# Recurrence stage: per-head key and query row buffers for the log-decay matmuls, with smaller x and ctx load rings

A Trainium2 kernel in raw Bass, reviewed for correctness before it was run.

## The reference

~~~python
import numpy as np
import jax
import jax.numpy as jnp
def _softmax(x, axis=-1):
    return jax.nn.softmax(x, axis=axis)
def _gelu(x):
    return jax.nn.gelu(x, approximate=True)
def _silu(x):
    return jax.nn.silu(x)
def _sigmoid(x):
    return jax.nn.sigmoid(x)
def _layernorm(x, axis=-1, eps=1e-05):
    m = jnp.mean(x, axis=axis, keepdims=True)
    v = jnp.var(x, axis=axis, keepdims=True)
    return (x - m) / jnp.sqrt(v + eps)
def _scatter_add(tgt, idx, src, axis=0):
    return tgt.at[idx].add(src)
def _segment_sum(src, seg, n):
    return jax.ops.segment_sum(src, seg, n)
kernel_name = 'mk_xattn_ffn_d1_seqx_r2_1e09b0'
def setup_inputs(seed: int=0):
    np.random.seed(seed)
    _w = jnp.asarray
    def _rec_inputs():
        import jax
        import jax.numpy as jnp
        _rk = jax.random.key(seed)
        x = -0.0005207 + 1.001 * jax.random.normal(jax.random.fold_in(_rk, 1), (32, 512, 512), jnp.float32)
        _lenS = 512 - jax.random.randint(jax.random.fold_in(_rk, 7), (32,), 0, max(1, 512 // 4) + 1, jnp.int32)
        _lenS2 = 512 - jax.random.randint(jax.random.fold_in(_rk, 8), (32,), 0, max(1, 512 // 4) + 1, jnp.int32)
        _ctx_1024P = jax.random.normal(jax.random.fold_in(_rk, 11), (32, 16, 512), jnp.float32)
        _ctx_1024c = jax.random.dirichlet(jax.random.fold_in(_rk, 511), 0.3 * jnp.ones((16,), jnp.float32), (32, 512))
        _ctx_1024t = jnp.einsum('bsk,bkd->bsd', _ctx_1024c, _ctx_1024P)
        _ctx_1024t = _ctx_1024t * jax.lax.rsqrt(jnp.mean(jnp.square(_ctx_1024t)) + 1e-12) * 0.953939
        ctx_1024 = -0.000514642 + 1.00011 * (_ctx_1024t + 0.3 * jax.random.normal(jax.random.fold_in(_rk, 611), (32, 512, 512), jnp.float32))
        return (x, ctx_1024)
    x, ctx_1024 = _rec_inputs()
    def _L0_xattn_setup():
        import jax, jax.numpy as jnp
        import numpy as np
        B, S, E, NH = (1, 1024, 512, 8)
        DH = E // NH
        EPS = 1e-06
        LN_EPS = 1e-05
        key = jax.random.key(seed)
        ks = jax.random.split(key, 8)
        q = jax.random.normal(ks[0], (B, S, E), dtype=jnp.float32)
        k = jax.random.normal(ks[1], (B, S, E), dtype=jnp.float32)
        v = jax.random.normal(ks[2], (B, S, E), dtype=jnp.float32)
        scale = 1.0 / np.sqrt(3 * E)
        igate_w = jax.random.normal(ks[3], (NH, 3 * E), dtype=jnp.float32) * scale
        igate_b = jax.random.normal(ks[4], (NH,), dtype=jnp.float32) * 0.1
        fgate_w = jax.random.normal(ks[5], (NH, 3 * E), dtype=jnp.float32) * scale
        fgate_b = jnp.linspace(3.0, 6.0, NH, dtype=jnp.float32)
        out_w = 1.0 + 0.1 * jax.random.normal(ks[6], (E,), dtype=jnp.float32)
        return {'q': q, 'k': k, 'v': v, 'igate_w': igate_w, 'igate_b': igate_b, 'fgate_w': fgate_w, 'fgate_b': fgate_b, 'out_w': out_w}
    _L0_xattn_all = _L0_xattn_setup()
    _L0_xattn_in = {k: v for k, v in _L0_xattn_all.items() if k in ('igate_w', 'igate_b', 'fgate_w', 'fgate_b', 'out_w')}
    del _L0_xattn_all
    def _L0_ffn_setup():
        import jax, jax.numpy as jnp
        import numpy as np
        S, B, D, H, DH = (2048, 8, 512, 16, 64)
        def _forward(x, Wg, Wq, bq, Wkv, bkv, Wo, bo, ln_g, ln_b):
            s_len, bsz, d_model = x.shape
            n_head, _, d_head = Wq.shape
            cap = s_len // n_head
            scale = 1.0 / d_head ** 0.5
            h = jnp.transpose(x, (1, 0, 2))
            t = h
            probs = jax.nn.softmax(h @ Wg, axis=-1)
            scores = jnp.transpose(probs, (0, 2, 1))
            _, idx = jax.lax.top_k(scores, cap)
            idx = jnp.sort(idx, axis=-1)
            hg = jnp.take_along_axis(h[:, None, :, :], idx[..., None], axis=2)
            hg = jnp.transpose(hg, (1, 0, 2, 3))
            q = jnp.einsum('hbcd,hde->hbce', hg, Wq) + bq[:, None, None, :]
            kv = jnp.einsum('hbcd,hde->hbce', hg, Wkv) + bkv[:, None, None, :]
            k, v = jnp.split(kv, 2, axis=-1)
            att = jnp.einsum('hbid,hbjd->hbij', q, k) * scale
            p = jax.nn.softmax(att, axis=1)
            av = jnp.einsum('hbij,hbjd->hbid', p, v)
            ao = jnp.einsum('hbid,hde->hbie', av, Wo) + bo
            tok = jnp.transpose(idx, (1, 0, 2))
            b_ids = jnp.arange(bsz)[None, :, None]
            outs = jnp.zeros_like(t).at[b_ids, tok].add(ao)
            y = t + outs
            mu = jnp.mean(y, axis=-1, keepdims=True)
            var = jnp.var(y, axis=-1, keepdims=True)
            yn = (y - mu) * jax.lax.rsqrt(var + 1e-05) * ln_g + ln_b
            return jnp.transpose(yn, (1, 0, 2))
        key = jax.random.key(seed)
        ks = jax.random.split(key, 6)
        s = 0.02
        return {'x': jax.random.normal(ks[0], (S, B, D), jnp.float32), 'attn_mask': jnp.zeros((S, S), jnp.bool_), 'Wg': jax.random.normal(ks[1], (D, H), jnp.float32) * s, 'Wq': jax.random.normal(ks[2], (H, D, DH), jnp.float32) * s, 'bq': jnp.zeros((H, DH), jnp.float32), 'Wkv': jax.random.normal(ks[3], (H, D, 2 * DH), jnp.float32) * s, 'bkv': jnp.zeros((H, 2 * DH), jnp.float32), 'Wo': jax.random.normal(ks[4], (H, DH, D), jnp.float32) * s, 'bo': jnp.zeros((D,), jnp.float32), 'ln_g': jnp.ones((D,), jnp.float32), 'ln_b': jnp.zeros((D,), jnp.float32)}
    _L0_ffn_all = _L0_ffn_setup()
    _L0_ffn_in = {k: v for k, v in _L0_ffn_all.items() if k in ('attn_mask', 'Wg', 'Wq', 'bq', 'Wkv', 'bkv', 'Wo', 'bo', 'ln_g', 'ln_b')}
    del _L0_ffn_all
    return {'x': x, 'ctx_1024': ctx_1024, 'L0_xattn_igate_w': _L0_xattn_in['igate_w'], 'L0_xattn_igate_b': _L0_xattn_in['igate_b'], 'L0_xattn_fgate_w': _L0_xattn_in['fgate_w'], 'L0_xattn_fgate_b': _L0_xattn_in['fgate_b'], 'L0_xattn_out_w': _L0_xattn_in['out_w'], 'L0_ffn_attn_mask': _L0_ffn_in['attn_mask'], 'L0_ffn_Wg': _L0_ffn_in['Wg'], 'L0_ffn_Wq': _L0_ffn_in['Wq'], 'L0_ffn_bq': _L0_ffn_in['bq'], 'L0_ffn_Wkv': _L0_ffn_in['Wkv'], 'L0_ffn_bkv': _L0_ffn_in['bkv'], 'L0_ffn_Wo': _L0_ffn_in['Wo'], 'L0_ffn_bo': _L0_ffn_in['bo'], 'L0_ffn_ln_g': _L0_ffn_in['ln_g'], 'L0_ffn_ln_b': _L0_ffn_in['ln_b']}
def reference(x, ctx_1024, L0_xattn_igate_w, L0_xattn_igate_b, L0_xattn_fgate_w, L0_xattn_fgate_b, L0_xattn_out_w, L0_ffn_attn_mask, L0_ffn_Wg, L0_ffn_Wq, L0_ffn_bq, L0_ffn_Wkv, L0_ffn_bkv, L0_ffn_Wo, L0_ffn_bo, L0_ffn_ln_g, L0_ffn_ln_b):
    import jax
    import jax.numpy as jnp
    def _L0_xattn_ref(q, k, v, igate_w, igate_b, fgate_w, fgate_b, out_w):
        import jax, jax.numpy as jnp
        import numpy as np
        B, S, E, NH = (1, 1024, 512, 8)
        DH = E // NH
        EPS = 1e-06
        LN_EPS = 1e-05
        Bq, Sq, Eq = q.shape
        nh = igate_b.shape[0]
        dh = Eq // nh
        gi = jnp.concatenate([q, k, v], axis=-1)
        ig = (gi @ igate_w.T + igate_b).transpose(0, 2, 1)
        fg = (gi @ fgate_w.T + fgate_b).transpose(0, 2, 1)
        qh = q.reshape(Bq, Sq, nh, dh).transpose(0, 2, 1, 3)
        kh = k.reshape(Bq, Sq, nh, dh).transpose(0, 2, 1, 3)
        vh = v.reshape(Bq, Sq, nh, dh).transpose(0, 2, 1, 3)
        log_f = jax.nn.log_sigmoid(fg)
        cs = jnp.cumsum(log_f, axis=-1)
        diff = cs[..., :, None] - cs[..., None, :]
        mask = jnp.tril(jnp.ones((Sq, Sq), dtype=bool))
        log_fg_mat = jnp.where(mask, diff, -jnp.inf)
        log_D = log_fg_mat + ig[..., None, :]
        max_log_D = jnp.max(log_D, axis=-1, keepdims=True)
        D = jnp.exp(log_D - max_log_D)
        qk = jnp.einsum('bhsd,bhtd->bhst', qh, kh) / jnp.sqrt(jnp.float32(dh))
        C = qk * D
        normalizer = jnp.maximum(jnp.abs(C.sum(-1, keepdims=True)), jnp.exp(-max_log_D))
        h = jnp.einsum('bhst,bhtd->bhsd', C / (normalizer + EPS), vh)
        mean = h.mean(-1, keepdims=True)
        var = ((h - mean) ** 2).mean(-1, keepdims=True)
        hn = (h - mean) / jnp.sqrt(var + LN_EPS)
        hn = hn * out_w.reshape(nh, dh)[None, :, None, :]
        return hn.transpose(0, 2, 1, 3).reshape(Bq, Sq, Eq)
    def _L0_ffn_ref(x, attn_mask, Wg, Wq, bq, Wkv, bkv, Wo, bo, ln_g, ln_b):
        import jax, jax.numpy as jnp
        import numpy as np
        S, B, D, H, DH = (2048, 8, 512, 16, 64)
        def _forward(x, Wg, Wq, bq, Wkv, bkv, Wo, bo, ln_g, ln_b):
            s_len, bsz, d_model = x.shape
            n_head, _, d_head = Wq.shape
            cap = s_len // n_head
            scale = 1.0 / d_head ** 0.5
            h = jnp.transpose(x, (1, 0, 2))
            t = h
            probs = jax.nn.softmax(h @ Wg, axis=-1)
            scores = jnp.transpose(probs, (0, 2, 1))
            _, idx = jax.lax.top_k(scores, cap)
            idx = jnp.sort(idx, axis=-1)
            hg = jnp.take_along_axis(h[:, None, :, :], idx[..., None], axis=2)
            hg = jnp.transpose(hg, (1, 0, 2, 3))
            q = jnp.einsum('hbcd,hde->hbce', hg, Wq) + bq[:, None, None, :]
            kv = jnp.einsum('hbcd,hde->hbce', hg, Wkv) + bkv[:, None, None, :]
            k, v = jnp.split(kv, 2, axis=-1)
            att = jnp.einsum('hbid,hbjd->hbij', q, k) * scale
            p = jax.nn.softmax(att, axis=1)
            av = jnp.einsum('hbij,hbjd->hbid', p, v)
            ao = jnp.einsum('hbid,hde->hbie', av, Wo) + bo
            tok = jnp.transpose(idx, (1, 0, 2))
            b_ids = jnp.arange(bsz)[None, :, None]
            outs = jnp.zeros_like(t).at[b_ids, tok].add(ao)
            y = t + outs
            mu = jnp.mean(y, axis=-1, keepdims=True)
            var = jnp.var(y, axis=-1, keepdims=True)
            yn = (y - mu) * jax.lax.rsqrt(var + 1e-05) * ln_g + ln_b
            return jnp.transpose(yn, (1, 0, 2))
        return _forward(x, Wg, Wq, bq, Wkv, bkv, Wo, bo, ln_g, ln_b)
    x = x + _L0_xattn_ref(_layernorm(x, axis=-1), ctx_1024, ctx_1024, L0_xattn_igate_w, L0_xattn_igate_b, L0_xattn_fgate_w, L0_xattn_fgate_b, L0_xattn_out_w)
    x = x + _L0_ffn_ref(_layernorm(x, axis=-1), L0_ffn_attn_mask, L0_ffn_Wg, L0_ffn_Wq, L0_ffn_bq, L0_ffn_Wkv, L0_ffn_bkv, L0_ffn_Wo, L0_ffn_bo, L0_ffn_ln_g, L0_ffn_ln_b)
    return x
_drawn_inputs = setup_inputs
def setup_inputs(seed=0):
    import zlib
    import numpy as np
    out = dict(_drawn_inputs(seed))
    spreads = {'L0_ffn_bq': (0.0, 2.0),
     'L0_ffn_bkv': (0.0, 2.0),
     'L0_ffn_bo': (0.0, 0.1),
     'L0_ffn_ln_g': (1.0, 0.2),
     'L0_ffn_ln_b': (0.0, 0.1)}
    factors = {'L0_xattn_igate_b': 64.0, 'L0_ffn_Wq': 8.0, 'L0_ffn_Wkv': 8.0, 'L0_ffn_Wo': 8.0}
    for name, (base, spread) in spreads.items():
        noise = np.random.default_rng([zlib.crc32(name.encode()), seed]).standard_normal(out[name].shape)
        drawn = base * np.exp(spread * noise) if base else spread * noise
        out[name] = jnp.asarray(drawn.astype(out[name].dtype))
    for name, factor in factors.items():
        out[name] = (out[name] * factor).astype(out[name].dtype)
    return out
~~~

## The kernel before

This version passed the check below.

Parts that the change does not touch are left out, as marked.

~~~python
from contextlib import ExitStack
import concourse.bass as bass
from concourse import mybir
ALU = mybir.AluOpType
ACT = mybir.ActivationFunctionType
AX = mybir.AxisListType
F32 = mybir.dt.float32
BF16 = mybir.dt.bfloat16
P = 128
MASKED = -1.0e30
LOWEST = -3.0e38
LN_EPS = 1e-5
DEN_EPS = 1e-6
class Rings:
    def __init__(self, steps, chunks):
        self.steps, self.chunks = steps, chunks
        self.transposed, self.small = {}, {}
        for g in steps:
            for kind, G in (("ctx", g + 8), ("hat", g + 8), ("x1", g - 3)):
                if 0 <= G < chunks:
                    self.transposed[kind, G] = len(self.transposed) + 1
            for slot in range(3):
                key = self.gate_key(g, slot)
                if key is not None:
                    self.small[key] = len(self.small) + 1
    def gate_key(self, g, slot):
        kind = (("gates", "columns", "logits"), ("cumsum", "g_rows", None), ("m_columns", None, None),
                ("rows", "router", None))[g % 4][slot]
        n = {"router": g // 4 - 1, "logits": g // 4 - 2}.get(kind, g // 4 + 1)
        return (kind, n) if kind and 0 <= n < self.chunks // 4 else None
def inner(G):
    return G - G // 4
def outer(G):
    return G + 1 - (G + 1) // 4
def log_at(G, kind):
    base = 3 * G - (G + 3) // 4
    if G % 4:
        return base + 1 + ("inter", 0, 1).index(kind)
    return base + 1 + kind
def after(eng, sem, value):
    if value > 0:
        eng.wait_ge(sem, value)
def recurrence_stage(nc, scope, nb, args, x1_dram, keep):
    x, ctx, consts, gate_w, gate_b, out_w, wg = args
    logits_all, rstd_all, moments = keep
    S, E = x.shape[1:]
    NC, KC, NH = S // P, E // P, 8
    DH = E // NH
    V = DH + 1
    NE = logits_all.shape[2]
    NG = 2 * NH
    GC = NG + NH
    CHUNKS = nb * NC
    AHEAD, BEHIND = 13, 5
    XR, CR, TR, HR, VR, NR = 20, 14, 9, 3, 3, 4
    steps = range(-AHEAD, CHUNKS + BEHIND)
    order = Rings(steps, CHUNKS)
    def sb(name, shape, dt=F32):
        return scope.enter_context(nc.sbuf_tensor("rec_" + name, shape, dt))
    def psum(name):
        return scope.enter_context(nc.psum_tensor("rec_" + name, [P, 4 * P], F32))
    def sem(name):
        return scope.enter_context(nc.semaphore("rec_" + name))
    xr = sb("x_ring", [P, XR, E])
    cin = sb("ctx_ring", [P, CR, E])
    xh = sb("x_hat", [P, HR, E])
    qt = sb("q_t", [P, TR, KC, P])
    kt = sb("k_t", [P, TR, KC, P])
    v1 = sb("v_one", [P, VR, NH, V])
    kw = sb("k_weighted", [P, 2, NH, DH])
    dmat = [sb(f"d{e}", [P, KC, P]) for e in range(2)]
    cmat = [sb(f"c{e}", [P, KC, P]) for e in range(2)]
    em = [sb(f"em{i}", [P, KC, P]) for i in range(2)]
    qe = [sb(f"q_inter{i}", [P, KC, P]) for i in range(2)]
    num = sb("num", [P, NR, NH, V])
    sq = sb("squares", [P, NH, DH])
    hn = [sb(f"hn{i}", [P, NH, DH]) for i in range(2)]
    state = sb("state", [P, KC, V])
    decayed = sb("decayed", [P, KC, V])
# ... lines 80 to 84 left out
    mask_bf = sb("mask_bf", [P, KC, P], BF16)
    sel_g = sb("sel_g", [P, 2, KC, P], BF16)
    sel_m = sb("sel_m", [P, 2, KC, P], BF16)
    sel_q = sb("sel_q", [P, 2, KC, P], BF16)
    gw_in = sb("gate_w_in", [P, 3, KC, NG])
    gq = sb("gate_q", [P, KC, 32])
    gk = sb("gate_k", [P, KC, 32])
    gbias = sb("gate_bias", [P, 1])
    w8 = sb("out_w8", [P, E])
    wr = sb("router_w", [P, KC, NE])
    wrc = sb("router_centred", [P, KC, 32])
    lsb = sb("logit_rows", [P, P])
    mean_w = sb("mean_w", [P, P])
    mhalf = sb("minus_half", [P, NH])
    deps = sb("den_eps", [P, 1])
    leps = sb("ln_eps", [P, 1])
    gsb = sb("gate_rows", [P, P])
    gates = [sb(f"gates{p}", [P, NC, 32]) for p in range(2)]
    absf = sb("abs_f", [P, NC, NH])
    lnf = sb("ln_f", [P, NC, NH])
    negf = sb("neg_f", [P, NC, NH])
    logf = sb("log_f", [P, NC, NH])
    cums = sb("cums", [P, NC, NH])
    gm = sb("gm", [P, 2, NC, NH])
    rest1 = sb("rest1", [P, 2, NC, NH])
    mrow = sb("m_rows", [NH, S])
    floor = sb("floor", [NH, S])
    exarg = sb("ex_arg", [P, 2, NC, NH])
    ex = [sb(f"ex{p}", [P, 2, NC, NH]) for p in range(2)]
    rin = sb("rows_in", [P, NC, 2, 4, NH], BF16)
    rows = [sb(f"rows{p}", [P, S], BF16) for p in range(2)]
    xstat = sb("x_stat", [P, 2, 6])
    xagg = sb("x_agg", [P, 4, 2])
    xve = sb("x_ve", [P, 2])
    xrn = sb("x_rn", [P, 4, 2])
    ystat = sb("y_stat", [P, 2, 6])
    yve = sb("y_ve", [P, NC])
    dab = sb("den_abs", [P, 2, NH])
    den = sb("den", [P, 2, NH])
    dsq = sb("den_sq", [P, 2, NH])
    ssum = sb("ssum", [P, 2, NH])
    harg = sb("harg", [P, 2, NH])
    hrs = sb("hrs", [P, 2, NH])
    l_ps = psum("l_ps")
    s_ps = [psum(f"s_ps{e}") for e in range(2)]
    o_ps = [psum(f"o_ps{e}") for e in range(2)]
    u_ps = psum("u_ps")
    tp_ps = psum("tp_ps")
    sm_ps = psum("sm_ps")
    x_in = [sem(f"x_in{i}") for i in range(8)]
    c_in = [sem(f"c_in{i}") for i in range(8)]
    x1_st = [sem(f"x1_st{i}") for i in range(4)]
    const_in, setup, link_s, mean_set, means = sem("const_in"), sem("setup"), sem("setup_link"), sem("mean_set"), sem("means")
    pool_set = sem("pool_set")
    x_link, x_var, x_ve, x_pow, x_rs = sem("x_link"), sem("x_var"), sem("x_ve_done"), sem("x_pow"), sem("x_rs")
    x_hat = sem("x_hat_done")
    tp_full, tp_read = sem("tp_full"), sem("tp_read")
    sm_full, sm_read = sem("sm_full"), sem("sm_read")
    abs_done, exp_done, ln_done, logf_done = sem("abs_done"), sem("exp_done"), sem("ln_done"), sem("logf_done")
    negf_done, negm_done = sem("negf_done"), sem("negm_done")
    part0, rest0, part1, rin_done = sem("part0"), sem("rest0"), sem("part1"), sem("rin_done")
    ex_done = sem("ex_done")
    v1_done, kw_done, qe_done, dec_done = sem("v1_done"), sem("kw_done"), sem("qe_done"), sem("dec_done")
    l_full, l_read, s_full, c_done = sem("l_full"), sem("l_read"), sem("s_full"), sem("c_done")
    o_full, o_read, u_full, st_done = sem("o_full"), sem("o_read"), sem("u_full"), sem("st_done")
    dab_done, den_done, dsq_done, sq_done = sem("dab_done"), sem("den_done"), sem("dsq_done"), sem("sq_done")
    ssum_done, harg_done = sem("ssum_done"), sem("harg_done")
    hrs_done, hn_done, hw_done, x1_done = sem("hrs_done"), sem("hn_done"), sem("hw_done"), sem("x1_done")
    y_link, y_var, y_ve, y_rs = sem("y_link"), sem("y_var"), sem("y_ve_done"), sem("y_rs")
    NLOADS = 9
    def valid(G):
        return 0 <= G < CHUNKS
    def dram_tile(t, G):
        return t[G // NC, G % NC * P:(G % NC + 1) * P, :]
    def small(eng, sig, key, step=0):
        after(eng, sig, order.small[key] + step)
    block = scope.enter_context(nc.Block())
    @block.sync
    def _(sp):
        for dst, src in ((ident[:], consts[0]), (triu[:], consts[1]), (ones[:], consts[2]), (gw_in[:], gate_w),
                         (gbias[:], gate_b), (w8[:], out_w), (wr[:], wg),
                         (kt[:].rearrange("p t k s -> p (t k s)")[:, 0:16 * P], consts[4:20].rearrange("n p f -> p n f")),
                         (qt[:].rearrange("p t k s -> p (t k s)")[:, 0:5 * P], consts[20:25].rearrange("n p f -> p n f"))):
            sp.dma_start(dst, src).then_inc(const_in, 16)
        def load_x(G):
            after(sp, x_var, G - 7)
            if G >= XR:
                sp.wait_ge(x1_st[G % 4], 16 * ((G - XR) // 4 + 1))
                sp.wait_ge(y_var, G - XR + 1)
                sp.wait_ge(tp_full, order.transposed["x1", G - XR])
            sp.dma_start(xr[:, G % XR, :], dram_tile(x, G)).then_inc(x_in[G % 8], 16)
        def load_ctx(G):
            old = G - CR
            if G >= 8:
                sp.wait_ge(tp_full, order.transposed["ctx", G - 8])
            after(sp, v1_done, old + 1)
            if old >= 0:
                sp.wait_ge(kw_done, outer(old))
            sp.dma_start(cin[:, G % CR, :], dram_tile(ctx, G)).then_inc(c_in[G % 8], 16)
        def store(G):
            sp.wait_ge(x1_done, G + 1)
            after(sp, x1_st[G % 4], 16 * (G // 4))
            sp.dma_start(dram_tile(x1_dram, G), xr[:, G % XR, :]).then_inc(x1_st[G % 4], 16)
        for g in steps:
            if valid(g + 13):
                load_x(g + 13)
            if valid(g + 12):
                load_ctx(g + 12)
            if valid(g - 3):
                store(g - 3)
        for i in range(4):
            sp.wait_ge(x1_st[i], 16 * (CHUNKS // 4))
    @block.gpsimd
    def _(pool):
        nc.gpsimd.memset(mean_w[:], 1.0 / E).then_inc(mean_set, 1)
        nc.gpsimd.memset(v1[:], 1.0)
        for p in range(2):
            nc.gpsimd.memset(rows[p][:], 0.0)
        nc.gpsimd.memset(rin[:], 0.0)
        nc.gpsimd.memset(deps[:], (DH * LN_EPS) ** 0.5 * DEN_EPS)
        nc.gpsimd.memset(leps[:], LN_EPS)
        nc.gpsimd.memset(floor[:], LOWEST)
        nc.gpsimd.memset(mhalf[:], -0.5).then_inc(pool_set, 1)
        pool.wait_ge(pool_set, 1)
        pool.wait_ge(setup, 1)
        def weigh_keys(G):
            n, c = divmod(G, NC)
            pool.wait_ge(ex_done, n + 1)
            if outer(G) > 2:
                pool.wait_ge(u_full, outer(G) - 2)
            pool.wait_ge(c_in[G % 8], 16 * (G // 8 + 1))
            w = ex[n % 2][:, 0, c, :].unsqueeze(2).broadcast_to([P, NH, DH])
            nc.gpsimd.tensor_tensor(kw[:, outer(G) % 2], cin[:, G % CR, :].rearrange("p (h d) -> p h d", h=NH), w,
                                    ALU.mult).then_inc(kw_done, 1)
        def values(G):
            n, c = divmod(G, NC)
            small(pool, sm_read, ("columns", n))
            if G >= VR:
                pool.wait_ge(o_full, G - VR + 1)
                pool.wait_ge(u_full, outer(G - VR))
            pool.wait_ge(c_in[G % 8], 16 * (G // 8 + 1))
            mean = gates[n % 2][:, c, NG:GC].unsqueeze(2).broadcast_to([P, NH, DH])
            nc.gpsimd.tensor_tensor(v1[:, G % VR, :, 0:DH], cin[:, G % CR, :].rearrange("p (h d) -> p h d", h=NH), mean,
                                    ALU.subtract).then_inc(v1_done, 1)
        def input_scales(G):
# ... lines 230 to 240 left out
        def log_forget(n):
            pool.wait_ge(ln_done, n + 1)
            pool.wait_ge(negf_done, n + 1)
            if n:
                small(pool, sm_full, ("cumsum", n - 1))
            nc.gpsimd.tensor_tensor(logf[:], negf[:], lnf[:], ALU.add).then_inc(logf_done, 1)
        def first_rest(n):
# ... lines 248 to 261 left out
        for g in steps:
            n = g // 4 + 1
            if valid(g + 9) and g % 2:
                input_scales(g + 9)
            if 0 <= n < nb and g % 4 == 1:
                log_forget(n)
            if 0 <= n < nb and g % 4 == 3:
                second_rest(n)
            if valid(g + 1):
# ... lines 271 to 277 left out
            if valid(g - 4) and g % 4 == 3:
                token_scales(g // 4 - 1)
            if 0 <= n < nb and g % 4 == 2:
                first_rest(n)
        pool.wait_ge(y_rs, nb)
    @block.tensor
    def _(pe):
# ... lines 285 to 288 left out
        mm.then_inc(means, 1)
        pe.wait_ge(setup, 1)
        pe.wait_ge(pool_set, 1)
        def turn(src, key):
            after(pe, tp_read, order.transposed[key] - 1)
            for k in range(KC):
                mm = nc.tensor.transpose(tp_ps[:, k * P:(k + 1) * P], src[:, k * P:(k + 1) * P], ident[:])
            mm.then_inc(tp_full, 1)
        def turn_ctx(G):
            pe.wait_ge(c_in[G % 8], 16 * (G // 8 + 1))
            turn(cin[:, G % CR, :], ("ctx", G))
        def turn_hat(G):
            pe.wait_ge(x_hat, G + 1)
            turn(xh[:, G % HR, :], ("hat", G))
        def turn_x1(G):
            pe.wait_ge(x1_done, G + 1)
            turn(xr[:, G % XR, :], ("x1", G))
        def gate_group(key):
            kind, n = key
            small(pe, sm_read, key, -1)
            if kind == "gates":
                pe.wait_ge(tp_read, order.transposed["hat", NC * n + NC - 1])
                for j in range(2 * KC):
                    src, w, k = (kt, gk, j) if j < KC else (qt, gq, j - KC)
                    for c in range(NC):
                        mm = nc.tensor.matmul(sm_ps[32 * c:32 * c + 32, 0:P], w[:, k, :], src[:, (NC * n + c) % TR, k, :],
                                              start=(j == 0), stop=(j == 2 * KC - 1))
            elif kind == "columns":
                mm = nc.tensor.transpose(sm_ps[:, 0:P], gsb[:], ident[:])
            elif kind == "cumsum":
                pe.wait_ge(logf_done, n + 1)
                lf = logf[:].rearrange("p c h -> p (c h)")
                nc.tensor.matmul(sm_ps[:, 0:NC * NH], triu[:], lf, start=True, stop=False)
                for d in range(1, NC):
                    mm = nc.tensor.matmul(sm_ps[:, d * NH:NC * NH], ones[:], lf[:, 0:(NC - d) * NH],
                                          start=False, stop=(d == NC - 1))
            elif kind == "g_rows":
                small(pe, sm_read, ("cumsum", n))
                for c in range(NC):
                    mm = nc.tensor.transpose(sm_ps[0:NH, c * P:(c + 1) * P], gm[:, 0, c, :], ident[:])
            elif kind == "m_columns":
                for c in range(NC):
                    nc.tensor.transpose(sm_ps[:, c * NH:(c + 1) * NH], mrow[:, c * P:(c + 1) * P], ident[0:NH, 0:NH])
                for c in range(NC):
                    o = (NC + c) * NH
                    mm = nc.tensor.matmul(sm_ps[:, o:o + NH], mrow[:, (c + 1) * P - 1:(c + 1) * P].broadcast_to([NH, P]),
                                          ident[0:NH, 0:NH], start=True, stop=True)
            elif kind == "rows":
                pe.wait_ge(rin_done, n + 1)
                o = sm_ps[0:64, 0:256].bitcast(BF16)
# ... lines 339 to 350 left out
        def scores(g):
            t = g % TR
            pe.wait_ge(tp_read, order.transposed["hat", g])
            after(pe, c_done, 2 * g)
            for k in range(KC):
                for e in range(2):
                    r = slice(DH * e, DH * (e + 1))
                    mm = nc.tensor.matmul(s_ps[e][:, k * P:(k + 1) * P], kt[r, t, k, :], qt[r, t, k, :],
                                          start=True, stop=True)
            mm.then_inc(s_full, 1)
        def log_inter(G):
            n, c = divmod(G, NC)
            small(pe, sm_read, ("rows", n))
            after(pe, l_read, log_at(G, "inter") - 1)
            src = rows[n % 2]
            for k in range(KC):
                o = l_ps[:, k * P:(k + 1) * P]
                nc.tensor.matmul(o, sel_q[:, 0, k, :], src[:, c * P:(c + 1) * P], start=(k == 0), stop=False)
                mm = nc.tensor.matmul(o, sel_q[:, 1, k, :], src[:, c * P - 1:c * P].broadcast_to([P, P]),
                                      start=False, stop=(k == KC - 1))
            mm.then_inc(l_full, 1)
        def log_decay(G, e):
            n, c = divmod(G, NC)
            small(pe, sm_read, ("rows", n))
            after(pe, l_read, log_at(G, e) - 1)
            cols = rows[n % 2][:, c * P:(c + 1) * P]
            nc.tensor.matmul(l_ps[:], ident_bf[:], mask_bf[:].rearrange("p k s -> p (k s)"), start=True, stop=False)
            nc.tensor.matmul(l_ps[:], cols, sel_g[:, e].rearrange("p k s -> p (k s)"), start=False, stop=False)
            for k in range(KC):
                mm = nc.tensor.matmul(l_ps[:, k * P:(k + 1) * P], sel_m[:, e, k, :], cols, start=False, stop=(k == KC - 1))
            mm.then_inc(l_full, 1)
        def products(g):
            c = g % NC
            pe.wait_ge(v1_done, g + 1)
            after(pe, o_read, 2 * g)
            if c > 0:
                pe.wait_ge(qe_done, inner(g))
                pe.wait_ge(st_done, outer(g - 1))
                for k in range(KC):
                    for s in range(0, P, DH):
                        for e in range(2):
                            r = slice(DH * e, DH * (e + 1))
                            nc.tensor.matmul(o_ps[e][s:s + DH, k * V:(k + 1) * V], qe[g % 2][r, k, s:s + DH],
                                             state[r, k, :], start=(k == 0), stop=False)
            for e in range(2):
                pe.wait_ge(c_done, 2 * g + e + 1)
                for k in range(KC):
                    for s in range(0, P, DH):
                        mm = nc.tensor.matmul(o_ps[e][s:s + DH, k * V:(k + 1) * V], cmat[e][:, k, s:s + DH],
                                              v1[:, g % VR, 2 * k + e, :], start=(c == 0),
                                              stop=(c == 0 or k == KC - 1))
            mm.then_inc(o_full, 1)
        def updates(g):
            pe.wait_ge(kw_done, outer(g))
            after(pe, st_done, outer(g) - 1)
            for k in range(KC):
                for e in range(2):
                    h = 2 * k + e
                    mm = nc.tensor.matmul(u_ps[DH * e:DH * (e + 1), k * V:(k + 1) * V], kw[:, outer(g) % 2, h, :],
                                          v1[:, g % VR, h, :], start=True, stop=True)
            mm.then_inc(u_full, 1)
        for g in steps:
# ... lines 413 to 446 left out
    def _(act):
        nc.scalar.preload_act_table_set("natural_log_exp_and_others")
        act.wait_ge(setup, 1)
        act.wait_ge(pool_set, 1)
        def put(dst, kind, G, scale=1.0):
            act.wait_ge(tp_full, order.transposed[kind, G])
            nc.scalar.activation(dst.rearrange("p k s -> p (k s)"), tp_ps[:], ACT.Copy, scale=scale).then_inc(tp_read, 1)
        def put_ctx(G):
            after(act, s_full, G - TR + 1)
            put(kt[:, G % TR], "ctx", G)
        def put_hat(G):
            after(act, s_full, G - TR + 1)
            if G - TR > 0:
                act.wait_ge(qe_done, inner(G - TR))
            put(qt[:, G % TR], "hat", G, DH ** -0.5)
        def put_x1(G):
            after(act, sm_full, order.small["router", G // NC - 1] if G >= NC else 0)
            put(yt[:, G % NC], "x1", G)
        def exponential(G, kind, dst):
            act.wait_ge(l_full, log_at(G, kind))
            nc.scalar.activation(dst[:].rearrange("p k s -> p (k s)"), l_ps[:], ACT.Exp).then_inc(l_read, 1)
        def inter_weights(G):
            if G >= 2:
# ... lines 470 to 472 left out
        def decay(g):
            after(act, st_done, outer(g - 1))
            act.wait_ge(l_read, log_at(g, "inter"))
            for k in range(KC):
                ins = nc.scalar.activation(decayed[:, k, :], state[:, k, :], ACT.Copy, scale=em[g % 2][:, k, P - 1:P])
# ... lines 478 to 481 left out
        def numerators(g):
            act.wait_ge(o_full, g + 1)
            if g >= NR:
                act.wait_ge(hn_done, g - NR + 1)
            for e in range(2):
                nc.scalar.activation(num[:, g % NR].rearrange("p (k e) d -> p e k d", e=2)[:, e],
                                     o_ps[e][:, 0:KC * V].rearrange("p (k d) -> p k d", k=KC), ACT.Copy
                                     ).then_inc(o_read, 1)
        def sum_sizes(G):
            act.wait_ge(o_read, 2 * G + 2)
            after(act, den_done, G - 1)
            nc.scalar.activation(dab[:, G % 2], num[:, G % NR, :, DH], ACT.Abs).then_inc(dab_done, 1)
        def squares(G):
            act.wait_ge(o_read, 2 * G + 2)
            after(act, ssum_done, G)
            nc.scalar.activation(sq[:], num[:, G % NR, :, 0:DH], ACT.Square).then_inc(sq_done, 1)
        def denominators(G):
            act.wait_ge(den_done, G + 1)
# ... lines 500 to 510 left out
        def parts(n, i):
            if i == 0:
                act.wait_ge(negm_done, n + 1)
                if n:
                    small(act, sm_full, ("rows", n - 1))
                nc.scalar.activation(rin[:, :, :, 0, :], gm[:].rearrange("p a c h -> p c a h"), ACT.Copy).then_inc(part0, 1)
            else:
                act.wait_ge(rest0, n + 1)
                nc.scalar.activation(rin[:, :, :, 1, :], rest1[:].rearrange("p a c h -> p c a h"), ACT.Copy
                                     ).then_inc(part1, 1)
        def normalise(G):
            act.wait_ge(x_rs, G // 2 + 1)
            if G >= HR:
                act.wait_ge(tp_full, order.transposed["hat", G - HR])
            nc.scalar.activation(xh[:, G % HR, :], xr[:, G % XR, :], ACT.Identity, bias=xrn[:, G % 4, 1:2],
                                 scale=xrn[:, G % 4, 0:1]).then_inc(x_hat, 1)
        def log_sigmoid(n):
            small(act, sm_read, ("columns", n))
            after(act, logf_done, n)
            nc.scalar.activation(negf[:], gates[n % 2][:, :, NH:NG], ACT.Relu, scale=-1.0).then_inc(negf_done, 1)
# ... lines 531 to 535 left out
        def gate_weights(n):
            small(act, sm_read, ("m_columns", n))
            if n >= 2:
                act.wait_ge(den_done, NC * (n - 1))
                act.wait_ge(kw_done, 3 * (n - 1))
            nc.scalar.activation(ex[n % 2][:], exarg[:], ACT.Exp).then_inc(ex_done, 1)
        for g in steps:
            n = g // 4 + 1
            if valid(g + 8):
                put_ctx(g + 8)
            if 0 <= n < nb and g % 4 == 3:
                parts(n, 1)
            if valid(g + 1) and (g + 1) % 4:
# ... lines 549 to 570 left out
            if valid(g + 1):
                decay_matrix(g + 1, 1)
            if 0 <= n < nb and g % 4 == 0:
                log_sigmoid(n)
            if 0 <= n < nb and g % 4 == 2:
                parts(n, 0)
                gate_weights(n)
# ... lines 578 to 580 left out
    def _(dve):
        vec = nc.vector
        k = [0]
        def link(ins):
            k[0] += 1
            ins.then_inc(link_s, 1)
            dve.wait_ge(link_s, k[0])
        raw = kt[:].rearrange("p t k s -> p (t k s)")
        more = qt[:].rearrange("p t k s -> p (t k s)")
        flat2 = "p e k s -> p (e k s)"
        dve.wait_ge(const_in, 16 * NLOADS)
        vec.memset(gk[:], 0.0)
        vec.memset(wrc[:], 0.0)
        link(vec.memset(gq[:], 0.0))
        vec.tensor_tensor(gk[:, :, 0:NG], gw_in[:, 1], gw_in[:, 2], ALU.add)
        vec.tensor_copy(gk[:, :, NG:GC], more[:, 4 * P:4 * P + KC * NH].rearrange("p (k h) -> p k h", k=KC))
        vec.tensor_scalar(gq[:, :, 0:NG], gw_in[:, 0], DH ** 0.5, None, ALU.mult)
        vec.tensor_scalar(w8[:], w8[:], DH ** 0.5, None, ALU.mult)
        vec.tensor_copy(ident_bf[:], ident[:])
        vec.tensor_copy(mask_bf[:], more[:, 0:P].unsqueeze(1).broadcast_to([P, KC, P]))
        vec.tensor_copy(sel_g[:].rearrange(flat2), raw[:, 0:8 * P])
        vec.tensor_copy(sel_m[:].rearrange(flat2), raw[:, 8 * P:16 * P])
        m4 = raw[:, 8 * P:16 * P].rearrange("p (e k s) -> p e k s", e=2, k=KC)
        for e in range(2):
            o = slice(DH * e, DH * (e + 1))
            vec.tensor_copy(sel_q[:, 0, :, o], m4[:, e, :, o])
            vec.tensor_scalar(sel_q[:, 1, :, o], m4[:, e, :, o], -1.0, None, ALU.mult)
        vec.memset(state[:], 0.0)
        dve.wait_ge(means, 1)
        vec.tensor_tensor(wrc[:, :, 0:NE], wr[:], sm_ps[:, 0:NE].unsqueeze(1).broadcast_to([P, KC, NE]), ALU.subtract
                          ).then_inc(setup, 1)
        dve.wait_ge(setup, 1)
        dve.wait_ge(pool_set, 1)
        def weigh(g, e):
            dve.wait_ge(s_full, g + 1)
            dve.wait_ge(l_read, log_at(g, e))
            if g:
                dve.wait_ge(o_full, g)
            vec.tensor_tensor(cmat[e][:].rearrange("p k s -> p (k s)"), s_ps[e][:],
                              dmat[e][:].rearrange("p k s -> p (k s)"), ALU.mult).then_inc(c_done, 1)
        def inter_queries(G):
            dve.wait_ge(l_read, log_at(G, "inter"))
            if G >= 2:
                dve.wait_ge(o_full, G - 1)
            vec.tensor_tensor(qe[G % 2][:], qt[:, G % TR], em[G % 2][:], ALU.mult).then_inc(qe_done, 1)
        def advance(g):
            c = g % NC
            up = u_ps[:, 0:KC * V].rearrange("p (k d) -> p k d", k=KC)
            dve.wait_ge(u_full, outer(g))
            if c == 0:
                vec.tensor_copy(state[:], up).then_inc(st_done, 1)
            else:
                dve.wait_ge(dec_done, 2 * (g // 4) + c)
                vec.tensor_tensor(state[:], decayed[:], up, ALU.add).then_inc(st_done, 1)
# ... lines 635 to 644 left out
        def head_norm(G):
            dve.wait_ge(hrs_done, G + 1)
            after(dve, x1_done, G - 1)
            vec.tensor_tensor(hn[G % 2][:], num[:, G % NR, :, 0:DH],
                              hrs[:, G % 2].unsqueeze(2).broadcast_to([P, NH, DH]), ALU.mult).then_inc(hn_done, 1)
        def input_moments(G):
# ... lines 651 to 672 left out
        def gate_step(key):
            kind, n = key
            p = n % 2
            small(dve, sm_full, key)
            if kind == "gates":
                vec.tensor_scalar(gsb[:], sm_ps[:, 0:P], gbias[:, 0:1], None, ALU.add).then_inc(sm_read, 1)
            elif kind == "columns":
                after(dve, v1_done, NC * (n - 1))
                vec.tensor_copy(gates[p][:].rearrange("p c g -> p (c g)"), sm_ps[:, 0:P]).then_inc(sm_read, 1)
            elif kind == "cumsum":
                vec.tensor_copy(cums[:].rearrange(flat), sm_ps[:, 0:NC * NH])
                after(dve, rest0, n)
                vec.tensor_tensor(gm[:, 0], gates[p][:, :, 0:NH], sm_ps[:, 0:NC * NH].rearrange("p (c h) -> p c h", c=NC),
                                  ALU.add).then_inc(sm_read, 1)
            elif kind == "g_rows":
                vec.tensor_tensor_scan(mrow[:], sm_ps[0:NH, :], floor[:], LOWEST, ALU.max, ALU.max
                                       ).then_inc(sm_read, 1)
            elif kind == "m_columns":
                small(dve, sm_read, ("cumsum", n))
                mcol = sm_ps[:, 0:2 * NC * NH].rearrange("p (j c h) -> p j c h", j=2, c=NC)
                after(dve, ex_done, n)
                vec.tensor_scalar(gm[:, 1], mcol[:, 0], -1.0, None, ALU.mult).then_inc(negm_done, 1)
                vec.tensor_tensor(exarg[:, 0], gm[:, 0], mcol[:, 1], ALU.subtract)
                vec.tensor_tensor(exarg[:, 1], cums[:], mcol[:, 0], ALU.subtract).then_inc(sm_read, 1)
            elif kind == "rows":
                vec.tensor_copy(rows[p][0:64, :], sm_ps[0:64, 0:256].bitcast(BF16)).then_inc(sm_read, 1)
            elif kind == "router":
                vec.tensor_copy(lsb[:], sm_ps[:, 0:P]).then_inc(sm_read, 1)
            elif kind == "logits":
                vec.tensor_copy(logits_all[:, :, :, n],
                                sm_ps[:, 0:P].rearrange("p (c h) -> p c h", c=NC)[:, :, 0:NE]).then_inc(sm_read, 1)
        for g in steps:
            if valid(g):
# ... lines 706 to 747 left out
def expert_stage(nc, scope, z, keep, x1_dram, wqkv, bqkv, wo_in, vecs, consts, tables, gather, prepared, vall, att):
# ... lines 749 to 753 left out
    UNITS, RING, EARLY = NE * NC, 6, 6
    K = 4 * NE
    NI = NB + 1 + NC
    def sb(name, shape, dt=F32):
        return scope.enter_context(nc.sbuf_tensor("exp_" + name, shape, dt))
    def psum(name):
        return scope.enter_context(nc.psum_tensor("exp_" + name, [P, 4 * P], F32))
    def sem(name):
        return scope.enter_context(nc.semaphore("exp_" + name))
# ... lines 763 to 958 left out
    def _(dve):
# ... lines 960 to 967 left out
        base = iotab[:, NB:NB + 1]
        def matches(src, value):
            link(vec.tensor_tensor(eq[:], src, value[:].unsqueeze(2).broadcast_to(full), ALU.is_equal))
        def numbered():
            link(vec.tensor_tensor(eq[:], eq[:], iota, ALU.mult))
        def route(c, part):
# ... lines 974 to 1011 left out
            elif 10 <= part <= 13:
                i, finish = divmod(part - 10, 2)
                if not finish:
                    link(vec.tensor_tensor(eq[:], iota, idx[:, c, :, i].unsqueeze(2).broadcast_to(full), ALU.is_equal))
                    link(vec.tensor_tensor(eq[:], eq[:], rstd, ALU.mult))
                else:
                    link(vec.tensor_reduce(rsel[:, c, :, i], eq[:], AX.X, ALU.add))
        def centre(h):
# ... lines 1020 to 1086 left out
def output_stage(nc, scope, z, x1_dram, out, prepared, scatter_tables, vall, att, spare):
    colv, sgs, epsv, tokid, ident, centres = scatter_tables
    wo, lg, lb, bo = prepared
    DH, E, NE, NC, NB, KC = z.DH, z.E, z.NE, z.NC, z.NB, z.KC
    HP = NE // 2
    POS = 64
    PIECES = 2 * KC * z.S // POS
    TILES = z.S // 4
    HALVES = TILES // 4
    XR, ZR, LEAD, BEHIND = 5, 8, 18, 6
    def sb(name, shape, dt=F32):
        return scope.enter_context(nc.sbuf_tensor("out_" + name, shape, dt))
    def psum(name):
        return scope.enter_context(nc.psum_tensor("out_" + name, [P, 4 * P], F32))
    def sem(name):
        return scope.enter_context(nc.semaphore("out_" + name))
# ... lines 1103 to 1156 left out
    def _(pool):
        nc.gpsimd.memset(mhalf[:], -0.5).then_inc(pool_set, 1)
        pool.wait_ge(pool_set, 1)
        def attend(c, n):
            q, i = divmod(n, 2)
            k = 4 * c + n
            hs = slice(8 * q, 8 * q + 8)
            p = att[:, c, :].rearrange("p (h i j) -> p h i j", i=2, j=2)[:, hs, i]
            full = [P, HP, DH]
# ... lines 1166 to 1197 left out
    def projected(u):
        return z_ps if u < 8 and u % 2 else p_ps
    @block.scalar
    def _(act):
# ... lines 1202 to 1226 left out
        def mark(T, part):
            H, q = divmod(T, 4)
            i = 4 * (H // 2) + q
            if part == 0:
                after(act, odd_done, i)
                nc.scalar.activation(dist[:], tokid[:], ACT.Abs, bias=colv[:, T:T + 1], scale=-1.0).then_inc(dist_done, 1)
            else:
                act.wait_ge(dist_done, i + 1)
                after(act, z_full, T - 7)
# ... lines 1236 to 1246 left out
        for T in range(-LEAD, TILES + 1):
# ... lines 1248 to 1256 left out
            U = T + 7 - (T + 3) % 8 + q
# ... lines 1258 to 1260 left out
    def _(pe):
        def sums_by_head(k):
            pe.wait_ge(av_done, k + 1)
            after(pe, at_read, k)
            c, n = divmod(k, 4)
            after(pe, r_read, 32 * (c - 1) + 4 * n + 3 if c else 0)
            for m in range(4):
                by_tile = r_ps[:, m * P:(m + 1) * P].rearrange("p (b t j) -> p b j t", t=4, j=4)
# ... lines 1269 to 1271 left out
        def project(u):
# ... lines 1273 to 1277 left out
            if u < 8:
                after(pe, first_read if u % 2 else p_read, u - u % 2)
            else:
                pe.wait_ge(p_read, 2 * u - 8)
            for hp in range(4 * g, 4 * g + 4):
                for e in range(2):
                    r = slice(DH * e, DH * (e + 1))
                    o = (hp - 4 * g) * P
                    mm = nc.tensor.matmul(projected(u)[e][:, o:o + P], wo[r, hp, P * k:P * k + P],
                                          avt[c % 2][r, hp, :, POS * b:POS * b + POS], start=True, stop=True)
            mm.then_inc(p_full, 1)
        def rows(T):
            S, t = divmod(T, 16)
            pe.wait_ge(p_read, 16 * S + 8)
# ... lines 1292 to 1298 left out
        def scatter(T):
            pe.wait_ge(r_read, T + 1)
            H, q = divmod(T, 4)
            if H % 2:
                pe.wait_ge(odd_done, 4 * (H // 2) + q + 1)
            else:
                pe.wait_ge(even_done, H // 2 + 1)
            hot = odd_hot if H % 2 else even_hot
            after(pe, z_read, T - 1)
            nc.tensor.matmul(z_ps[T % 2][:], hot[:, q, :], ao[T % 4], start=True, stop=True).then_inc(z_full, 1)
        for n in range(4):
            sums_by_head(n)
        for T in range(-LEAD, TILES):
            if T >= 0:
                scatter(T)
            if 0 <= T + 2 < TILES:
                rows(T + 2)
            if T % 2 == 0 and T + LEAD < 2 * PIECES:
                project((T + LEAD) // 2)
# ... lines 1318 to 1386 left out
def program(nc, x, ctx, consts, gate_w, gate_b, out_w, wg, wqkv, bqkv, wo_in, vecs, out, x1_dram):
    NB, S, E = x.shape
    NE = wqkv.shape[1]
    z = Shapes(NB, S, E, NE, wqkv.shape[3] // 3)
    with ExitStack() as kept:
        def sb(name, shape, dt=F32):
            return kept.enter_context(nc.sbuf_tensor(name, shape, dt))
# ... lines 1394 to 1401 left out
        with ExitStack() as scope:
            gather = (scope.enter_context(nc.sbuf_tensor("rowid", [P, z.NC, NE, 2], mybir.dt.uint32)),
                      scope.enter_context(nc.sbuf_tensor("rsel", [P, z.NC, NE, 2], F32)))
# ... lines 1405 to 1434 left out
def gate_bias_layout(igate_b, fgate_b):
    import numpy as np
    b = np.concatenate([igate_b, fgate_b, np.zeros(16, igate_b.dtype)])
    return np.ascontiguousarray(np.tile(b, 4).reshape(128, 1))
def kernel(**inputs):
# ... lines 1440 to 1445 left out
    E, NE = wg.shape
    DH = wq.shape[2]
# ... lines 1448 to 1462 left out
    aps = [nc.dram_tensor(k, v.shape, F32, kind="ExternalInput").ap() for k, v in arrays.items()]
    shape = arrays["in_x"].shape
    out = nc.dram_tensor("out", shape, F32, kind="ExternalOutput").ap()
    x1_dram = nc.dram_tensor("x1_scratch", shape, F32, kind="Internal").ap()
# ... lines 1467 to 1469 left out
~~~

## The change

The log-decay matrix for chunks after the first of a sequence is now built from one K=64 matmul per head, in place of a wide selector matmul plus four selector matmuls at K=128. Two bf16 buffers, `key_rows` and `query_rows`, hold the split parts of the gate and max rows per head, next to constant ones and zeros. Two DMAs per sequence on the sync queue spread them out of `rows`. To make room in SBUF, the x ring shrinks from 20 to 17 slots and the ctx ring from 14 to 12.

~~~diff
--- before.py
+++ after.py
@@ -51,9 +51,9 @@
     NG = 2 * NH
     GC = NG + NH
     CHUNKS = nb * NC
     AHEAD, BEHIND = 13, 5
-    XR, CR, TR, HR, VR, NR = 20, 14, 9, 3, 3, 4
+    XR, CR, TR, HR, VR, NR = 17, 12, 9, 3, 3, 4
     steps = range(-AHEAD, CHUNKS + BEHIND)
     order = Rings(steps, CHUNKS)
     def sb(name, shape, dt=F32):
         return scope.enter_context(nc.sbuf_tensor("rec_" + name, shape, dt))
@@ -112,8 +112,10 @@
     exarg = sb("ex_arg", [P, 2, NC, NH])
     ex = [sb(f"ex{p}", [P, 2, NC, NH]) for p in range(2)]
     rin = sb("rows_in", [P, NC, 2, 4, NH], BF16)
     rows = [sb(f"rows{p}", [P, S], BF16) for p in range(2)]
+    key_rows = sb("key_rows", [P, NH, S - P], BF16)
+    query_rows = sb("query_rows", [P, NH, S - P], BF16)
     xstat = sb("x_stat", [P, 2, 6])
     xagg = sb("x_agg", [P, 4, 2])
     xve = sb("x_ve", [P, 2])
     xrn = sb("x_rn", [P, 4, 2])
@@ -135,8 +137,10 @@
     c_in = [sem(f"c_in{i}") for i in range(8)]
     x1_st = [sem(f"x1_st{i}") for i in range(4)]
     const_in, setup, link_s, mean_set, means = sem("const_in"), sem("setup"), sem("setup_link"), sem("mean_set"), sem("means")
     pool_set = sem("pool_set")
+    rows_zero = sem("rows_zero")
+    spread_in = [sem(f"spread_in{p}") for p in range(2)]
     x_link, x_var, x_ve, x_pow, x_rs = sem("x_link"), sem("x_var"), sem("x_ve_done"), sem("x_pow"), sem("x_rs")
     x_hat = sem("x_hat_done")
     tp_full, tp_read = sem("tp_full"), sem("tp_read")
     sm_full, sm_read = sem("sm_full"), sem("sm_read")
@@ -180,8 +184,16 @@
             after(sp, v1_done, old + 1)
             if old >= 0:
                 sp.wait_ge(kw_done, outer(old))
             sp.dma_start(cin[:, G % CR, :], dram_tile(ctx, G)).then_inc(c_in[G % 8], 16)
+        def spread_rows(n):
+            sp.wait_ge(setup, 1)
+            small(sp, sm_read, ("rows", n))
+            if n >= 2:
+                sp.wait_ge(l_full, log_at(NC * (n - 2) + NC - 1, 1))
+            o, src = DH * (n % 2), rows[n % 2]
+            sp.dma_start(key_rows[o:o + 4], src[0:32, P:S]).then_inc(spread_in[n % 2], 16)
+            sp.dma_start(query_rows[o + 4:o + 8], src[32:64, P:S]).then_inc(spread_in[n % 2], 16)
         def store(G):
             sp.wait_ge(x1_done, G + 1)
             after(sp, x1_st[G % 4], 16 * (G // 4))
             sp.dma_start(dram_tile(x1_dram, G), xr[:, G % XR, :]).then_inc(x1_st[G % 4], 16)
@@ -189,8 +201,10 @@
             if valid(g + 13):
                 load_x(g + 13)
             if valid(g + 12):
                 load_ctx(g + 12)
+            if 0 <= g // 4 + 1 < nb and g % 4 == 3:
+                spread_rows(g // 4 + 1)
             if valid(g - 3):
                 store(g - 3)
         for i in range(4):
             sp.wait_ge(x1_st[i], 16 * (CHUNKS // 4))
@@ -200,8 +214,10 @@
         nc.gpsimd.memset(v1[:], 1.0)
         for p in range(2):
             nc.gpsimd.memset(rows[p][:], 0.0)
         nc.gpsimd.memset(rin[:], 0.0)
+        nc.gpsimd.memset(key_rows[:], 1.0)
+        nc.gpsimd.memset(query_rows[:], 0.0).then_inc(rows_zero, 1)
         nc.gpsimd.memset(deps[:], (DH * LN_EPS) ** 0.5 * DEN_EPS)
         nc.gpsimd.memset(leps[:], LN_EPS)
         nc.gpsimd.memset(floor[:], LOWEST)
         nc.gpsimd.memset(mhalf[:], -0.5).then_inc(pool_set, 1)
@@ -374,11 +390,19 @@
             small(pe, sm_read, ("rows", n))
             after(pe, l_read, log_at(G, e) - 1)
             cols = rows[n % 2][:, c * P:(c + 1) * P]
             nc.tensor.matmul(l_ps[:], ident_bf[:], mask_bf[:].rearrange("p k s -> p (k s)"), start=True, stop=False)
-            nc.tensor.matmul(l_ps[:], cols, sel_g[:, e].rearrange("p k s -> p (k s)"), start=False, stop=False)
-            for k in range(KC):
-                mm = nc.tensor.matmul(l_ps[:, k * P:(k + 1) * P], sel_m[:, e, k, :], cols, start=False, stop=(k == KC - 1))
+            if c == 0:
+                nc.tensor.matmul(l_ps[:], cols, sel_g[:, e].rearrange("p k s -> p (k s)"), start=False, stop=False)
+                for k in range(KC):
+                    mm = nc.tensor.matmul(l_ps[:, k * P:(k + 1) * P], sel_m[:, e, k, :], cols, start=False,
+                                          stop=(k == KC - 1))
+            else:
+                pe.wait_ge(spread_in[n % 2], 32 * (n // 2 + 1))
+                r, s = slice(DH * (n % 2), DH * (n % 2 + 1)), slice((c - 1) * P, c * P)
+                for k in range(KC):
+                    mm = nc.tensor.matmul(l_ps[:, k * P:(k + 1) * P], key_rows[r, 2 * k + e, s], query_rows[r, 2 * k + e, s],
+                                          start=False, stop=(k == KC - 1))
             mm.then_inc(l_full, 1)
         def products(g):
             c = g % NC
             pe.wait_ge(v1_done, g + 1)
@@ -604,8 +628,11 @@
         for e in range(2):
             o = slice(DH * e, DH * (e + 1))
             vec.tensor_copy(sel_q[:, 0, :, o], m4[:, e, :, o])
             vec.tensor_scalar(sel_q[:, 1, :, o], m4[:, e, :, o], -1.0, None, ALU.mult)
+        dve.wait_ge(rows_zero, 1)
+        for p in range(2):
+            vec.memset(query_rows[DH * p:DH * p + 8], 1.0)
         vec.memset(state[:], 0.0)
         dve.wait_ge(means, 1)
         vec.tensor_tensor(wrc[:, :, 0:NE], wr[:], sm_ps[:, 0:NE].unsqueeze(1).broadcast_to([P, KC, NE]), ALU.subtract
                           ).then_inc(setup, 1)
~~~

## The check

The check is the build for the chip, then a run in the instruction-level simulator with its race detector on. The run must end, and the outputs must be finite and agree with the reference within bounds. The ways it can end:

A. it passes
B. a data race: two accesses to the same memory (SBUF, PSUM or DRAM) that nothing orders, a PSUM bank conflict among them
C. a semaphore race: a wait that different increments can meet, or an increment or clear that is not ordered with a wait and can change what the wait sees
D. deadlock or hang: instructions wait on each other for ever, whether the build finds the cycle, the simulator stops, or the run times out
E. NaN or inf turns up in an output or on the way
F. wrong values: finite, but they differ from the reference by more than the check allows
G. a read of memory that was never written or still holds another tile's data, or an access out of bounds
H. the build refuses the kernel: no space, an operand or instruction that the hardware rules do not allow, or a check of the builder such as low-precision accumulation
I. the chip stops the program with an error

## The review, before the run

**x ring, the place that deserves the least trust.** `load_x` is not in the diff and still says `sp.wait_ge(x1_st[G % 4], 16 * ((G - XR) // 4 + 1))`. The chunk that last held the slot is G - XR, and its store increments `x1_st[(G - XR) % 4]`. With XR = 20 the two indices agree because 20 is a multiple of 4. With XR = 17 they differ by one.

- The first guarded load is G = 17, issued at g = 4. The slot's old chunk is 0, whose store went out at g = 3 and counts on `x1_st[0]`.
- The code waits for `x1_st[17 % 4] = x1_st[1]` to reach 16 * (0 // 4 + 1) = 16.
- Only `store(1)` can first raise `x1_st[1]`. It is issued by `store(g - 3)` at g = 4, after `load_x(g + 13)` in the same loop body and on the same in-order sync program.
- The sync engine therefore waits for an instruction that it issues later itself. With 32 sequences of 4 chunks, CHUNKS is 128, so G = 17 is certainly reached.
- The other engines drain what is loaded (x through 16, ctx through 15) and then stop.

With the matching index, 17 would work: load g + 13 needs the store of g - 4, issued one step earlier. Later trips have a second defect. At G = 20 the wait names chunk 0's store while the slot belongs to chunk 3. That would leave a load with no wait on that store, but it lies behind the hang.

**ctx ring.** At step g, `load_ctx(g + 12)` replaces chunk g. It waits for `v1_done` at g + 1, `kw_done` at outer(g), and the transpose of G - 8, which is later than chunk g's. Those cover all readers, and none of them needs a later sync instruction. `c_in[G % 8]` does not depend on CR. Safe.

**New buffers at setup.** Pool fills `key_rows`, then `query_rows` with `.then_inc(rows_zero, 1)`. DVE waits `rows_zero` before setting 8 partitions at 0 and at 64 to 1.0, and its `setup` increment follows. `spread_rows` waits `setup`. PE waits `setup` and `pool_set`. Ordered, and no byte is read unwritten.

**Spread semaphores.** Each n adds 2 * 16 to `spread_in[n % 2]`. PE waits 32 * (n // 2 + 1), the full total for n = 0, 2, … and n = 1, 3, …. The DMAs for n wait `l_full` at the last log-decay of n - 2, so no later increment can fill an earlier wait. The next DVE write of `rows[p]` follows `sm_full` of rows n + 2, which PE raises after its own spread wait for n. Safe.

**Layout.** `rin` orders rows as (a, part, head), so src rows 0:32 fold into 4 partitions by 8 heads, and rows 32:64 likewise. Key parts meet query ones, key ones meet the -m parts, and the rest is 1 * 0. The slice `(c - 1) * P : c * P` matches `P:S`. Values are right.

**DMA shapes.** Source is [32, 384] and destination [4, 8, 384], with equal counts. The constant loads already pair a 2-D with a 3-D pattern. Each side keeps partitions in dim 0, as the Trainium skill's "SBUF — State Buffer" page asks of operands. A small build risk remains.

**PSUM.** `l_ps` is opened by a full `ident_bf` matmul with start=True, followed by four K=64 matmuls on one row half. `products` already mixes K=64 and K=128 in one bank. `l_read` still guards the bank.

**Space.** 10240 bytes per partition are freed and 12288 added. A rough sum of the visible recurrence buffers and the kept outputs gives about 200 KB, against about 208 KiB usable. It probably fits, though some allocations are not shown.

Chances: A 2%, B 2%, C 1%, D 90%, E 0.5%, F 1%, G 0.5%, H 2.5%, I 0.5%.

Forecast: D

## The result

The version deadlocked.

~~~text
DeadlockException: Deadlock detected!
simulate(): machine quiescent with 14 timeline(s) still parked — deadlock:
  core 0 I-132: parked on SemWait { wait: SyncWait { sync_type: semaphore, id: 117, ant_name: Some("rec_x1_st1"), wait_mode: sem_ge_imm, wait_value: Some(16), wait_reg: None }, receive_overhead_ns: 0 }
  core 0 I-1821: parked on SemWait { wait: SyncWait { sync_type: semaphore, id: 145, ant_name: Some("rec_part0"), wait_mode: sem_ge_imm, wait_value: Some(3), wait_reg: None }, receive_overhead_ns: 35 }
  core 0 I-1823: parked on DeviceAcquire { device: Engine { engine: Pool, component: WAIT_STAGE }, role: OTHER, parts: DeviceParts { mask: 65535, mode: 0 } }
  core 0 I-19083: parked on SemWait { wait: SyncWait { sync_type: semaphore, id: 130, ant_name: Some("rec_x_var"), wait_mode: sem_ge_imm, wait_value: Some(18), wait_reg: None }, receive_overhead_ns: 4 }
  core 0 I-24712: parked on SemWait { wait: SyncWait { sync_type: semaphore, id: 101, ant_name: Some("rec_x_in1"), wait_mode: sem_ge_imm, wait_value: Some(48), wait_reg: None }, receive_overhead_ns: 11 }
  core 0 I-5178: parked on DeviceAcquire { device: Engine { engine: PE, component: WAIT_STAGE }, role: OTHER, parts: DeviceParts { mask: 65535, mode: 0 } }
  core 0 I-5178: parked on SemWait { wait: SyncWait { sync_type: semaphore, id: 136, ant_name: Some("rec_tp_read"), wait_mode: sem_ge_imm, wait_value: Some(34), wait_reg: None }, receive_overhead_ns: 29 }
  core 0 I-5179: parked on DeviceAcquire { device: Engine { engine: PE, component: WAIT_STAGE }, role: OTHER, parts: DeviceParts { mask: 65535, mode: 0 } }
  core 0 I-5180: parked on DeviceAcquire { device: Engine { engine: PE, component: WAIT_STAGE }, role: OTHER, parts: DeviceParts { mask: 65535, mode: 0 } }
  core 0 I-5181: parked on DeviceAcquire { device: Engine { engine: PE, component: WAIT_STAGE }, role: OTHER, parts: DeviceParts { mask: 65535, mode: 0 } }
  core 0 I-5184: parked on DeviceAcquire { device: Engine { engine: PE, component: WAIT_STAGE }, role: OTHER, parts: DeviceParts { mask: 65535, mode: 0 } }
  Core 0: SP waits for an instruction of its own.
  Core 0: SP is stuck at I-132 (EventSemaphore, just before kernel.py:179): rec_x1_st1 (Sem117) is 0 and must be >= 16. SP I-139 (DMACopy, kernel.py:199) would add 16, but comes 4 instructions after this wait, on the same engine; 31 more instructions would add to it.
[cut]
~~~

## The repair

A later version passed the same check. Against the failing version:

~~~diff
--- before.py
+++ after.py
@@ -167,19 +167,19 @@
     def _(sp):
         for dst, src in ((ident[:], consts[0]), (triu[:], consts[1]), (ones[:], consts[2]), (gw_in[:], gate_w),
                          (gbias[:], gate_b), (w8[:], out_w), (wr[:], wg),
                          (kt[:].rearrange("p t k s -> p (t k s)")[:, 0:16 * P], consts[4:20].rearrange("n p f -> p n f")),
                          (qt[:].rearrange("p t k s -> p (t k s)")[:, 0:5 * P], consts[20:25].rearrange("n p f -> p n f"))):
             sp.dma_start(dst, src).then_inc(const_in, 16)
         def load_x(G):
             after(sp, x_var, G - 7)
             if G >= XR:
-                sp.wait_ge(x1_st[G % 4], 16 * ((G - XR) // 4 + 1))
+                sp.wait_ge(x1_st[(G - XR) % 4], 16 * ((G - XR) // 4 + 1))
                 sp.wait_ge(y_var, G - XR + 1)
                 sp.wait_ge(tp_full, order.transposed["x1", G - XR])
             sp.dma_start(xr[:, G % XR, :], dram_tile(x, G)).then_inc(x_in[G % 8], 16)
         def load_ctx(G):
             old = G - CR
             if G >= 8:
                 sp.wait_ge(tp_full, order.transposed["ctx", G - 8])
             after(sp, v1_done, old + 1)
             if old >= 0:
~~~

## Why

**The fault.** The change sets `XR` from 20 to 17 and leaves this line in `load_x` as it was:

`sp.wait_ge(x1_st[G % 4], 16 * ((G - XR) // 4 + 1))`

The wait is meant for the store of the chunk that last held the slot, G - XR. That store increments `x1_st[(G - XR) % 4]`. The two indices agree only when `XR` is a multiple of 4. That held at 20 and fails at 17, where the wait names the semaphore of chunk G - 16.

**Order in the code.** The sync program takes one step g at a time: `load_x(g + 13)`, `load_ctx(g + 12)`, sometimes `spread_rows`, then `store(g - 3)`.

- The guard `if G >= XR` is first met at G = 17, which is step g = 4.
- There the wait is on `x1_st[17 % 4] = x1_st[1]` for 16 * (0 // 4 + 1) = 16.
- Only `store` increments `x1_st`. The chunks that use index 1 are 1, 5, …, 125, and the first is `store(1)`.
- `store(1)` is `store(g - 3)` of the same step g = 4, so it stands behind the wait on the same engine.

The wait comes first in code order and its only possible first increment comes later. The sync engine waits for itself.

**The message.** "rec_x1_st1 (Sem117) is 0 and must be >= 16" is this wait. Counting file lines from the repair's hunk header, line 179 is the x load's `dma_start` and line 199 is the one in `store`. The tool says the increment "comes 4 instructions after this wait, on the same engine; 31 more instructions would add to it". One plus 31 is 32, the number of chunks below 128 with remainder 1.

The wait for `rec_x_in1` to reach 48 fits chunk 17, since `x_in[17 % 8]` needs 16 * (17 // 8 + 1) = 48. Some engine is waiting for the load that was never issued. `rec_x_var` at 18 fits the same chunk, counting from zero.

**The wrong index on other trips.** Let old = G - 17.

- Where old % 4 is 0, 1 or 2, the wait asks for the store of chunk old + 1, which follows the load in the same step. Each such trip would block.
- Where old % 4 is 3, the wait asks for the store of chunk old - 3. At G = 20 that is chunk 0, while the slot holds chunk 3. No wait shown would then hold the load's write until the store's read is done. This was not run, because the program stops at G = 17.

**The repair.** It changes that one line to `x1_st[(G - XR) % 4]`. At G = 17 the wait becomes `x1_st[0]` at 16, met by `store(0)`, issued at g = 3. In general, load g + 13 waits for the store of g - 4, issued one step earlier. The value 16 * (old // 4 + 1) is that store's own total. In `store`, `after(sp, x1_st[G % 4], 16 * (G // 4))` keeps increments of one semaphore in turn.

This is a cure: the wait now names the semaphore of the slot's last chunk whatever `XR` is, so the weak trips wait for the right store too. It does not make every depth work: at an `XR` of 16 or less the awaited store would again stand behind the load in the sync program. The passing version keeps `XR` at 17.

**What had no part in it.** `CR` at 12, `key_rows`, `query_rows`, `spread_rows`, `rows_zero`, `spread_in` and the new branch in `log_decay` are all unchanged in the version that passed.

**Not settled.** The chains that park the waits on `rec_part0` and `rec_tp_read` run through lines left out above. Nothing in the part of the report shown points to a second independent cycle, and the passing repair speaks against one.

## On a chip

It would hang on a chip too: the sync engine's in-order stream would stop at a wait whose only increments stand behind it. This rests on the code and on the Trainium skill's "Debugging Trainium Hangs" page, which lists unsatisfiable semaphore waits among the causes of kernel hangs; no chip run is shown.

## The review in hindsight

The review named the line, the trip and the outcome. The deciding step was to read a line outside the diff against the changed constant: "With XR = 20 the two indices agree because 20 is a multiple of 4. With XR = 17 they differ by one."

It then placed the two instructions in program order at g = 4, with `load_x(17)` before `store(1)`, which separates a hang from a mere wrong index. The tool's count on `rec_x1_st1` and its remark about an instruction "on the same engine" confirm both points.

It also worked out that the matching index makes 17 work, since the needed store lies one step earlier. That is the repair. Its findings on the ctx ring, the spread semaphores and the values of the new matmuls are borne out by the passing version. Its doubts about space and the DMA shapes, held as a small build risk, came to nothing.

It described the weak wait at G = 20 without the general pattern. Three trips out of four block and one is too weak, which would have shown that the hang is no accident of the first trip. This did not affect the forecast.

## What to carry to other kernels

When a ring's depth changes, look for every wait that guards the reuse of a slot and picks a semaphore from a set by chunk index, and check that it uses the index of the chunk that last held the slot. In such a wait, indexing by the new chunk works only while the depth is a multiple of the number of semaphores in the set. Then place the awaited increment in program order: if every increment that could meet the wait stands behind it on the same engine, the engine blocks itself. A matching index does not settle this, so check the order again for the new depth.
